# A change to a kernel

A Trainium2 kernel in raw Bass. Each change is traced through the code before it is run; then its result is given, and at the end why.

## The inputs

The reference program's inputs, by name, type and shape:

~~~text
x: float32 [16, 256, 512]
ctx_2048: float32 [16, 256, 512]
g_xattn: float32 [1]
g_ffn: float32 [1]
L0_xattn_time_decay: float32 [512]
L0_xattn_time_first: float32 [512]
L0_ffn_W1: float32 [2048, 512]
L0_ffn_W2: float32 [512, 2048]
L0_ffn_W3: float32 [2048, 512]
~~~

## The kernel

This version passes the check below.

~~~python
from contextlib import ExitStack
import numpy as np
import concourse.bass as bass
from concourse import mybir
F32 = mybir.dt.float32
F16 = mybir.dt.float16
BF16 = mybir.dt.bfloat16
I32 = mybir.dt.int32
ALU = mybir.AluOpType
ACT = mybir.ActivationFunctionType
P = 128
B, T, D, H = 16, 256, 512, 2048
TOK = 512
NB = TOK // T
CHUNKS = B * T // TOK
RUNS = CHUNKS + 1
KT = D // P
SLOTS = H // P
LAG = 2
HBUF = 4
EPS = 1e-5
F16_MAX = 65504.0
RSQRT_MAGIC = float(0x5F3759DF)
NEWTON = 3
LN_STEPS = 2 + 3 * NEWTON
WP = 4
PW = H // WP
FLYS = (3, 2, 2, 3)
STAT_STEP = [(0, 1), (2, 0), (11, 1), (13, 0)]
FRONT1_END = 11
SPLIT_SLOT = {1: 6, 2: 7, 4: 8, 6: 9, 8: 10, 10: 11}
LO_ON_VECTOR = (2, 3, 4, 5, 7, 9, 11)
def flamingo_block(nc, x_in, v_in, tdf_in, gx_in, gf_in, w1_in, w3_in, w2_in, had_in, out):
    with ExitStack() as ctx:
        def sb(name, shape, dt):
            return ctx.enter_context(nc.sbuf_tensor(name, shape, dt))
        def ps(name, shape):
            return ctx.enter_context(nc.psum_tensor(name, shape, F32))
        def sem(name):
            return ctx.enter_context(nc.semaphore(name))
        w1h, w1l = sb("w1h", [P, WP, KT, PW], F16), sb("w1l", [P, WP, KT, PW], BF16)
        w3h, w3l = sb("w3h", [P, WP, KT, PW], F16), sb("w3l", [P, WP, KT, PW], BF16)
        w2h, w2l = sb("w2h", [P, KT, SLOTS, P], F16), sb("w2l", [P, KT, SLOTS, P], BF16)
        xin = sb("xin", [P, KT, TOK], F32)
        v = sb("v", [P, KT, TOK], F32)
        x1 = sb("x1", [P, 2, KT, TOK], F32)
        xc = sb("xc", [P, KT, TOK], F32)
        ea = sb("ea", [P, KT, TOK], F32)
        eb = sb("eb", [P, KT, TOK], F32)
        bv = sb("bv", [P, KT, TOK], F32)
        psum2 = sb("psum2", [P, 2, TOK], F32)
        var_eps = sb("var_eps", [P, TOK], F32)
        rstd = sb("rstd", [P, TOK], F32)
        newton_tmp = sb("newton_tmp", [P, TOK], F32)
        xn = sb("xn", [P, 2, KT * TOK], F32)
        xnh = [xn[:, par, 0:KT * TOK // 2].bitcast(F16).rearrange("p (k n) -> p k n", k=KT)
               for par in range(2)]
        xnl = [xn[:, par, KT * TOK // 2:].bitcast(BF16).rearrange("p (k n) -> p k n", k=KT)
               for par in range(2)]
        work = sb("work", [P, 9 * TOK], F32)
        th = work[:, 0:2 * TOK].rearrange("p (b n) -> p b n", b=2)
        hf = work[:, 2 * TOK:4 * TOK].rearrange("p (b n) -> p b n", b=2)
        hh = work[:, 4 * TOK:6 * TOK].bitcast(F16).rearrange("p (b n) -> p b n", b=HBUF)
        hl = work[:, 6 * TOK:8 * TOK].bitcast(BF16).rearrange("p (b n) -> p b n", b=HBUF)
        ug = work[:, 8 * TOK:9 * TOK]
        had = sb("hadamard", [P, 2, P], F32)
        ones = sb("ones", [P, P], F32)
        cc = sb("cc", [P, 6, KT], F32)
        td, tf, exp_td, decay, bias_a, bias_b = (cc[:, i, :] for i in range(6))
        gt = sb("gt", [P, 4], F32)
        def last_pieces(w):
            return w[:, WP // 2:, :, :].rearrange("p a k n -> p (a k n)").bitcast(F32)
        raw = [x1[:, 1, :, :].rearrange("p k n -> p (k n)"), xn[:, 1, :],
               work[:, 0:4 * TOK], work[:, 4 * TOK:8 * TOK]]
        fw = [(last_pieces(w3h), last_pieces(w3l)), (last_pieces(w1h), last_pieces(w1l))]
        po = ps("po", [P, KT, TOK])
        pg = ps("pg", [P, TOK])
        pl = ps("pl", [P, TOK])
        pst = ps("pst", [P, 2, TOK])
        x_half, v_half = ([sem(f"{name}_half{h}") for h in range(2)] for name in "xv")
        x_loaded, v_loaded = sem("x_loaded"), sem("v_loaded")
        const_loaded, had_loaded = sem("const_loaded"), sem("had_loaded")
        raw_loaded = [sem(f"raw_loaded{i}") for i in range(4)]
        out_stored = [sem("out_stored0"), sem("out_stored1")]
        ones_set, biases = sem("ones_set"), sem("biases")
        cst_exp, cst_tanh, cst_decay = sem("cst_exp"), sem("cst_tanh"), sem("cst_decay")
        had_mm = sem("had_mm")
        had_read = sem("had_read")
        fly_add, fly_sub = sem("fly_add"), sem("fly_sub")
        raw_hi, raw_clamped = sem("raw_hi"), sem("raw_clamped")
        raw_lo_vector, raw_lo_pool = sem("raw_lo_vector"), sem("raw_lo_pool")
        pair_sum, chan_sum = sem("pair_sum"), sem("chan_sum")
        stat = sem("stat")
        centred, squared, normed = sem("centred"), sem("squared"), sem("normed")
        newton = sem("newton")
        exp_a, exp_b = sem("exp_a"), sem("exp_b")
        weighed = sem("weighed")
        scan_b, scan_a = sem("scan_b"), sem("scan_a")
        num_done, den_done = sem("num_done"), sem("den_done")
        rec_done, y_done, x1_done = sem("rec_done"), sem("y_done"), sem("x1_done")
        xn_hi, xn_lo = sem("xn_hi"), sem("xn_lo")
        gate, lin, down = sem("gate"), sem("lin"), sem("down")
        tanhed, gated, hidden = sem("tanhed"), sem("gated"), sem("hidden")
        hid_hi, hid_lo = sem("hid_hi"), sem("hid_lo")
        final = sem("final")
        down_tail, tail_stored = sem("down_tail"), sem("tail_stored")
        def wait(eng, s, count):
            if not isinstance(count, int) or count > 0:
                eng.wait_ge(s, count)
        class Run:
            def __init__(self, r, par=0, turn=0):
                self.r, self.par, self.turn = r, par, turn
                self.half = isinstance(r, int) and r < 2
                self.cols = slice(r * T, r * T + T) if self.half else slice(0, TOK)
                self.n = T if self.half else TOK
                self.batches = (r,) if self.half else range(NB)
            def previous(self):
                return Run(0) if self.half else Run(self.r - 1, 1 - self.par)
            def tile(self, j):
                return self.r * SLOTS + (j + 1)
            def downs(self, j):
                if self.half and self.r == 0:
                    return j + 1
                return self.r * SLOTS + (j + 1 - LAG)
            def nth(self, k, of):
                return self.r * of + (k + 1)
        def run_loop(eng, body, last=RUNS - 1):
            with eng.Fori(0, (last - 2) // 2) as i:
                for k in range(2):
                    body(Run(i * 2 + (2 + k), 1 - k, i))
        def front_steps(run, j):
            if not run.half:
                ahead = Run(run.r + 1, 1 - run.par, run.turn)
                return [(ahead, j)]
            at, start, end = run.r * SLOTS + j, FRONT1_END + 1, 2 * SLOTS - 1
            return ([(Run(1), e) for e in range(SLOTS) if e * FRONT1_END // (SLOTS - 1) == at] +
                    [(Run(2, 1), e) for e in range(SLOTS)
                     if start + e * (end - start) // (SLOTS - 1) == at])
        pieces = [("w1", 0), ("w3", 0)] + [("w2", q) for q in range(KT)]
        pieces += [(w, p) for p in range(1, WP) for w in ("w1", "w3")]
        W2_0, LATE = 2, 2 + KT
        place = [2, 3] + [0, 1] * (len(pieces) // 2 - 1)
        loads = [place[:n + 1].count(place[n]) for n in range(len(pieces))]
        parts = {"w1": (w1h, w1l), "w3": (w3h, w3l), "w2": (w2h, w2l)}
        def wait_split(eng, n):
            on_vector = sum(m < n for m in LO_ON_VECTOR)
            wait(eng, raw_lo_vector, on_vector)
            wait(eng, raw_lo_pool, n - on_vector)
        def hi_of(n):
            return parts[pieces[n][0]][0][:, pieces[n][1], :, :].rearrange("p a b -> p (a b)")
        def lo_of(n):
            return parts[pieces[n][0]][1][:, pieces[n][1], :, :].rearrange("p a b -> p (a b)")
        def split_source(n):
            q = n - W2_0
            return fw[q % 2][FLYS[q] % 2] if pieces[n][0] == "w2" else raw[place[n]]
        def weights_lo(eng, n, done):
            eng.wait_ge(raw_clamped, n + 1)
            eng.tensor_tensor(lo_of(n), split_source(n), hi_of(n), ALU.subtract).then_inc(done, 1)
        def butterfly(eng, q, stage, op, half, done):
            if stage == 0:
                eng.wait_ge(had_read, KT * q + KT)
                if q >= 2:
                    wait_split(eng, W2_0 + q - 1)
            else:
                eng.wait_ge(fly_add, sum(FLYS[:q]) + stage)
                eng.wait_ge(fly_sub, sum(FLYS[:q]) + stage)
            src, dst = (fw[q % 2][(stage + i) % 2] for i in range(2))
            inner = P << (FLYS[q] - 1 - stage)
            a = src.rearrange("p (o h i) -> p o h i", h=2, i=inner)
            b = dst.rearrange("p (o h i) -> p o h i", h=2, i=inner)
            eng.tensor_tensor(b[:, :, half, :], a[:, :, 0, :], a[:, :, 1, :], op).then_inc(done, 1)
        block = ctx.enter_context(nc.Block())
        @block.sync
        def _(sp):
            raw_in = {"w1": w1_in, "w3": w3_in, "w2": w2_in}
            def load_weights(n):
                if W2_0 + 2 <= n < LATE + 2:
                    sp.wait_ge(had_mm, KT * (n - W2_0 - 1))
                elif n >= LATE + 2:
                    wait_split(sp, n - 1)
                w, p = pieces[n]
                sp.dma_start(raw[place[n]], raw_in[w][p]).then_inc(raw_loaded[place[n]], 16)
            def load_half(dst, src, half, loaded):
                cols = slice(half * T, half * T + T)
                sp.dma_start(dst[:, :, cols], src[0][:, :, cols]).then_inc(loaded[half], 16)
            def load(c):
                sp.wait_ge(x1_done, c * KT + KT)
                sp.dma_start(xin[:, :, :], x_in[c]).then_inc(x_loaded, 16)
                sp.wait_ge(num_done, c * KT + KT)
                sp.dma_start(v[:, :, :], v_in[c]).then_inc(v_loaded, 16)
            def store(c, par):
                sp.wait_ge(final, c * KT + KT)
                sp.dma_start(out[c], x1[:, par, :, :]).then_inc(out_stored[par], 16)
            def steady(run):
                store(run.r - 2, 1 - run.par)
                load(run.r + 1)
            load_half(xin, x_in, 0, x_half)
            load_weights(0)
            sp.dma_start(cc[:, 0:2, :], tdf_in).then_inc(const_loaded, 16)
            sp.dma_start(gt[:, 0:1], gx_in.partition_broadcast(P)).then_inc(const_loaded, 16)
            sp.dma_start(gt[:, 1:2], gf_in.partition_broadcast(P)).then_inc(const_loaded, 16)
            sp.dma_start(had[:, :, :], had_in).then_inc(had_loaded, 16)
            load_weights(W2_0)
            load_weights(1)
            load_half(v, v_in, 0, v_half)
            load_weights(W2_0 + 1)
            load_half(xin, x_in, 1, x_half)
            load_half(v, v_in, 1, v_half)
            for n in range(W2_0 + 2, LATE):
                load_weights(n)
            for n in range(LATE, len(pieces)):
                load_weights(n)
            load(1)
            load(2)
            run_loop(sp, steady, last=RUNS - 3)
            steady(Run(RUNS - 3, 1))
            store(CHUNKS - 3, 1)
            store(CHUNKS - 2, 0)
            for d in range(KT):
                sp.wait_ge(final, CHUNKS * KT - KT + d + 1)
                sp.dma_start(out[CHUNKS - 1][:, d, :], x1[:, 1, d, :]).then_inc(tail_stored, 16)
            sp.wait_ge(out_stored[0], 16 * (CHUNKS // 2))
            sp.wait_ge(out_stored[1], 16 * (CHUNKS // 2 - 1))
            sp.wait_ge(tail_stored, 16 * KT)
        @block.tensor
        def _(pe):
            def statistic(run, k):
                bank = pst[:, k % 2, run.cols]
                if run.half:
                    if k == 0:
                        pe.wait_ge(x_half[run.r], 16)
                    elif k == 2:
                        pe.wait_ge(x1_done, run.nth(KT - 1, KT))
                    else:
                        pe.wait_ge(squared, run.nth(k // 2, 2))
                    src = (xin, eb, x1[:, 0, :, :], eb)[k][:, :, run.cols]
                    for t in range(KT):
                        mm = pe.matmul(bank, ones[:, :], src[:, t, :], start=(t == 0),
                                       stop=(t == KT - 1))
                    mm.then_inc(stat, 1)
                else:
                    pe.wait_ge(chan_sum, run.nth(k, 4) - 8)
                    if k % 2 == 0:
                        pe.wait_ge(centred, run.nth(k // 2, 2) - 1)
                    pe.matmul(bank, ones[:, :], psum2[:, 0, :], start=True, stop=True).then_inc(stat, 1)
            def hadamard(q, g):
                bits = KT - 1 if FLYS[q] == 2 else KT // 2
                n = W2_0 + q
                pe.wait_ge(raw_loaded[place[n]], 16 * loads[n])
                if True:
                    wait(pe, had_read, KT * (q - 1) + g + 1)
                    sources = [s for s in range(KT) if (s ^ g) & ~bits == 0]
                    for s in sources:
                        negated = bin(g & s & bits).count("1") % 2
                        mm = pe.matmul(po[:, g, :], had[:, negated, :],
                                       raw[place[n]][:, s * TOK:(s + 1) * TOK],
                                       start=(s == sources[0]), stop=(s == sources[-1]))
                    mm.then_inc(had_mm, 1)
            def up(run, j, wh, wl, bank, freed, done):
                wait(pe, freed, run.tile(j - 1))
                piece, col = j // (PW // P), j % (PW // P) * P
                for k in range(KT):
                    hi, lo = wh[:, piece, k, col:col + P], wl[:, piece, k, col:col + P]
                    nh, nl = xnh[run.par][:, k, run.cols], xnl[run.par][:, k, run.cols]
                    pe.matmul(bank[:, 0:run.n], hi, nh, start=(k == 0), stop=False)
                    pe.matmul(bank[:, 0:run.n], hi, nl, start=False, stop=False)
                    mm = pe.matmul(bank[:, 0:run.n], lo, nh, start=False, stop=(k == KT - 1))
                mm.then_inc(done, 1)
            def down_tile(run, j, d):
                b, first = j % HBUF, j == 0 and not (run.half and run.r == 1)
                acc, h, l = po[:, d, run.cols], hh[:, b, run.cols], hl[:, b, run.cols]
                pe.matmul(acc, w2h[:, d, j, :], h, start=first, stop=False, skip_group_check=True)
                pe.matmul(acc, w2h[:, d, j, :], l, start=False, stop=False, skip_group_check=True)
                return pe.matmul(acc, w2l[:, d, j, :], h, start=False, stop=(j == SLOTS - 1),
                                 skip_group_check=True)
            def down_product(run, j):
                pe.wait_ge(hid_hi, run.tile(j))
                pe.wait_ge(hid_lo, run.tile(j))
                for d in range(KT):
                    if j == 0 and not run.half:
                        pe.wait_ge(final, run.nth(d, KT) - 2 * KT)
                    mm = down_tile(run, j, d)
                mm.then_inc(down, 1)
            def ffn(run, front=True):
                pe.wait_ge(xn_hi, run.nth(0, 1))
                pe.wait_ge(xn_lo, run.nth(0, 1))
                for j in range(SLOTS):
                    steps = front_steps(run, j) if front else []
                    if run.half and run.r == 0:
                        if j % (PW // P) == 0:
                            wait_split(pe, LATE + 2 * (j * P // PW) if j else W2_0)
                        if j == LAG:
                            wait_split(pe, LATE)
                    up(run, j, w1h, w1l, pg, gated, gate)
                    for ahead, step in steps:
                        if (step, 0) in STAT_STEP:
                            statistic(ahead, STAT_STEP.index((step, 0)))
                    up(run, j, w3h, w3l, pl, hidden, lin)
                    for ahead, step in steps:
                        if (step, 1) in STAT_STEP:
                            statistic(ahead, STAT_STEP.index((step, 1)))
                    if j >= LAG:
                        down_product(run, j - LAG)
                    elif not run.half:
                        down_product(run.previous(), SLOTS - LAG + j)
            pe.wait_ge(ones_set, 1)
            statistic(Run(0), 0)
            statistic(Run(0), 1)
            pe.wait_ge(had_loaded, 16)
            for q in range(2):
                for g in range(KT):
                    hadamard(q, g)
            hadamard(2, 0)
            statistic(Run(0), 2)
            hadamard(2, 1)
            statistic(Run(0), 3)
            hadamard(2, 2)
            hadamard(2, 3)
            for g in range(KT):
                hadamard(3, g)
            ffn(Run(0))
            ffn(Run(1))
            run_loop(pe, ffn)
            last = Run(RUNS - 1, 1)
            ffn(last, front=False)
            for d in range(KT):
                for j in range(SLOTS - LAG, SLOTS):
                    pe.wait_ge(hid_hi, last.tile(j))
                    pe.wait_ge(hid_lo, last.tile(j))
                    mm = down_tile(last, j, d)
                mm.then_inc(down_tail, 1)
        @block.scalar
        def _(act):
            def squares(run, k):
                act.wait_ge(centred, run.nth(k, 2))
                act.activation(eb[:, :, run.cols], xc[:, :, run.cols], ACT.Square).then_inc(squared, 1)
            def exps(run, e, bias, done):
                act.wait_ge(normed, run.nth(0, 2))
                for k in range(KT):
                    act.activation(e[:, k, run.cols], xc[:, k, run.cols], ACT.Exp,
                                   bias=bias[:, k:k + 1]).then_inc(done, 1)
            def norm_hi(run):
                act.wait_ge(normed, run.nth(1, 2))
                if not run.half:
                    act.wait_ge(lin, run.tile(-1) - SLOTS)
                act.copy(xnh[run.par][:, :, run.cols], xc[:, :, run.cols]).then_inc(xn_hi, 1)
            def tanh(run, j):
                act.wait_ge(gate, run.tile(j))
                wait(act, gated, run.tile(j - 2))
                act.activation(th[:, j % 2, 0:run.n], pg[:, 0:run.n], ACT.Tanh,
                               scale=0.5).then_inc(tanhed, 1)
            def weights_hi(n):
                if pieces[n][0] == "w2":
                    flown = sum(FLYS[:n - W2_0 + 1])
                    act.wait_ge(fly_add, flown)
                    act.wait_ge(fly_sub, flown)
                else:
                    act.wait_ge(raw_loaded[place[n]], 16 * loads[n])
                if n == LATE + 2:
                    wait_split(act, LATE)
                act.copy(hi_of(n), split_source(n)).then_inc(raw_hi, 1)
            def read_hadamard(q):
                if q >= 2:
                    act.wait_ge(fly_add, sum(FLYS[:q - 1]))
                    act.wait_ge(fly_sub, sum(FLYS[:q - 1]))
                    if FLYS[q - 2] % 2 == 0:
                        wait_split(act, W2_0 + q - 1)
                for g in range(KT):
                    act.wait_ge(had_mm, KT * q + g + 1)
                    act.mul(fw[q % 2][0][:, g * TOK:(g + 1) * TOK], po[:, g, :],
                            float(0.5 / np.sqrt(H))).then_inc(had_read, 1)
            def front_step(run, step):
                if step == 0:
                    squares(run, 0)
                elif step == 3:
                    exps(run, ea, bias_a, exp_a)
                    exps(run, eb, bias_b, exp_b)
                elif step == 11:
                    squares(run, 1)
                elif step == 14:
                    norm_hi(run)
            def ffn(run, front=True):
                for j in range(SLOTS):
                    tanh(run, j)
                    if run.half and run.r == 0:
                        if j == 0:
                            weights_hi(LATE - 1)
                        if j in SPLIT_SLOT:
                            weights_hi(SPLIT_SLOT[j])
                    for ahead, step in front_steps(run, j) if front else []:
                        front_step(ahead, step)
            act.wait_ge(const_loaded, 48)
            act.activation(exp_td, td, ACT.Exp).then_inc(cst_exp, 1)
            act.activation(gt[:, 2:4], gt[:, 0:2], ACT.Tanh).then_inc(cst_tanh, 1)
            act.wait_ge(cst_exp, 1)
            act.activation(decay, exp_td, ACT.Exp, scale=-1.0).then_inc(cst_decay, 1)
            act.wait_ge(biases, 2)
            weights_hi(0)
            squares(Run(0), 0)
            weights_hi(1)
            read_hadamard(0)
            exps(Run(0), eb, bias_b, exp_b)
            exps(Run(0), ea, bias_a, exp_a)
            read_hadamard(1)
            squares(Run(0), 1)
            weights_hi(2)
            read_hadamard(2)
            norm_hi(Run(0))
            weights_hi(3)
            weights_hi(4)
            read_hadamard(3)
            ffn(Run(0))
            ffn(Run(1))
            run_loop(act, ffn)
            ffn(Run(RUNS - 1, 1), front=False)
        @block.vector
        def _(dve):
            def centre(run, k):
                dve.wait_ge(stat, run.nth(2 * k, 4))
                if k == 0:
                    wait(dve, xn_hi, run.r)
                    wait(dve, xn_lo, run.r)
                else:
                    dve.wait_ge(x1_done, run.nth(KT - 1, KT))
                src = (xin if k == 0 else x1[:, run.par, :, :])[:, :, run.cols]
                mean = pst[:, 0:1, run.cols].to_broadcast([P, KT, run.n])
                dve.tensor_tensor(xc[:, :, run.cols], src, mean, ALU.subtract).then_inc(centred, 1)
            def rsqrt(run, k):
                base = run.r * (2 * LN_STEPS)
                at = k * LN_STEPS
                ve, rs, nt = (buf[:, 0:run.n] for buf in (var_eps, rstd, newton_tmp))
                dve.wait_ge(stat, run.nth(2 * k + 1, 4))
                dve.tensor_scalar(ve, pst[:, 1, run.cols], EPS, None, ALU.add).then_inc(newton, 1)
                dve.wait_ge(newton, base + (at + 1))
                dve.tensor_scalar(rs.bitcast(I32), ve.bitcast(I32), -0.5, RSQRT_MAGIC,
                                  ALU.mult, ALU.add).then_inc(newton, 1)
                for s in range(NEWTON):
                    step = at + 2 + 3 * s
                    dve.wait_ge(newton, base + step)
                    dve.tensor_tensor(nt, rs, rs, ALU.mult).then_inc(newton, 1)
                    dve.wait_ge(newton, base + (step + 1))
                    dve.scalar_tensor_tensor(out=nt, in0=nt, scalar=-0.5, in1=ve,
                                             op0=ALU.mult, op1=ALU.mult).then_inc(newton, 1)
                    dve.wait_ge(newton, base + (step + 2))
                    dve.scalar_tensor_tensor(out=rs, in0=nt, scalar=1.5, in1=rs,
                                             op0=ALU.add, op1=ALU.mult).then_inc(newton, 1)
            def normalise(run, k):
                dve.wait_ge(newton, run.nth(k, 2) * LN_STEPS)
                dve.wait_ge(squared, run.nth(k, 2))
                scale = rstd[:, 0:run.n].unsqueeze(1).to_broadcast([P, KT, run.n])
                dve.tensor_tensor(xc[:, :, run.cols], xc[:, :, run.cols], scale,
                                  ALU.mult).then_inc(normed, 1)
            def weigh(run):
                if run.half:
                    dve.wait_ge(v_half[run.r], 16)
                else:
                    dve.wait_ge(v_loaded, run.r * 16 - 16)
                cols = run.cols
                dve.wait_ge(exp_b, run.nth(KT - 1, KT))
                dve.tensor_tensor(bv[:, :, cols], eb[:, :, cols], v[:, :, cols],
                                  ALU.mult).then_inc(weighed, 1)
                dve.wait_ge(exp_a, run.nth(KT - 1, KT))
                dve.tensor_tensor(v[:, :, cols], ea[:, :, cols], v[:, :, cols],
                                  ALU.mult).then_inc(weighed, 1)
            def scan(run, buf, done):
                dve.wait_ge(weighed, run.nth(1, 2))
                for k in range(KT):
                    for b in run.batches:
                        seq = buf[:, k, b * T:(b + 1) * T]
                        last = dve.tensor_tensor_scan(seq, decay[:, k:k + 1].to_broadcast([P, T]), seq,
                                                      0.0, ALU.mult, ALU.add)
                    last.then_inc(done, 1)
            def reciprocal(run, k):
                dve.wait_ge(den_done, run.nth(k, KT))
                dve.reciprocal(eb[:, k, run.cols], eb[:, k, run.cols]).then_inc(rec_done, 1)
            def residual(run, k):
                dve.wait_ge(y_done, run.nth(k, KT))
                if k == 0 and not run.half:
                    wait_split(dve, len(pieces))
                dve.scalar_tensor_tensor(out=x1[:, run.par, k, run.cols], in0=bv[:, k, run.cols],
                                         scalar=gt[:, 2:3], in1=xin[:, k, run.cols], op0=ALU.mult,
                                         op1=ALU.add).then_inc(x1_done, 1)
            def norm_lo(run):
                dve.wait_ge(xn_hi, run.nth(0, 1))
                dve.tensor_tensor(xnl[run.par][:, :, run.cols], xc[:, :, run.cols],
                                  xnh[run.par][:, :, run.cols], ALU.subtract).then_inc(xn_lo, 1)
            def gate_times(run, j):
                wait(dve, hidden, run.tile(j - 1))
                dve.wait_ge(tanhed, run.tile(j))
                dve.scalar_tensor_tensor(out=ug[:, 0:run.n], in0=th[:, j % 2, 0:run.n], scalar=1.0,
                                         in1=pg[:, 0:run.n], op0=ALU.add,
                                         op1=ALU.mult).then_inc(gated, 1)
            def times_lin(run, j):
                dve.wait_ge(lin, run.tile(j))
                dve.wait_ge(gated, run.tile(j))
                wait(dve, hid_lo, run.tile(j - 2))
                dve.tensor_tensor(hf[:, j % 2, run.cols], ug[:, 0:run.n], pl[:, 0:run.n],
                                  ALU.mult).then_inc(hidden, 1)
            def hidden_hi(run, j):
                if not run.half or j >= HBUF:
                    dve.wait_ge(down, run.downs(j - HBUF))
                dve.wait_ge(hidden, run.tile(j))
                dve.tensor_scalar(hh[:, j % HBUF, run.cols], hf[:, j % 2, run.cols], F16_MAX, -F16_MAX,
                                  ALU.min, ALU.max).then_inc(hid_hi, 1)
            def finish(c, par, d, done, count):
                dve.wait_ge(done, count)
                dve.scalar_tensor_tensor(out=x1[:, par, d, :], in0=po[:, d, :], scalar=gt[:, 3:4],
                                         in1=x1[:, par, d, :], op0=ALU.mult,
                                         op1=ALU.add).then_inc(final, 1)
            def clamp(n):
                dve.wait_ge(raw_hi, n + 1)
                dve.tensor_scalar(hi_of(n), hi_of(n), F16_MAX, -F16_MAX, ALU.min,
                                  ALU.max).then_inc(raw_clamped, 1)
            def sums(q, stage):
                butterfly(dve, q, stage, ALU.add, 0, fly_add)
            def front_step_early(run, step):
                if step == 3:
                    normalise(run, 0)
                if 7 <= step <= 10:
                    reciprocal(run, step - 7)
                if step == 14:
                    normalise(run, 1)
            def front_step_late(run, step):
                if step == 0:
                    centre(run, 0)
                elif step == 2:
                    rsqrt(run, 0)
                elif step == 4:
                    weigh(run)
                elif step == 5:
                    scan(run, ea, scan_b)
                elif step == 6:
                    scan(run, v, scan_a)
                    if not isinstance(run.r, int):
                        dve.wait_ge(out_stored[run.par], run.turn * 16 + 16)
                elif 7 <= step <= 10:
                    residual(run, step - 7)
                elif step == 11:
                    centre(run, 1)
                elif step == 13:
                    rsqrt(run, 1)
                elif step == 14:
                    norm_lo(run)
            def ffn(run, front=True):
                for j in range(SLOTS):
                    steps = front_steps(run, j) if front else []
                    if j == LAG and not run.half:
                        for d in range(KT):
                            finish(run.r - 2, 1 - run.par, d, down, run.downs(-1))
                    gate_times(run, j)
                    if j > 0:
                        hidden_hi(run, j - 1)
                    elif not run.half or run.r > 0:
                        hidden_hi(run.previous(), SLOTS - 1)
                    if run.half and run.r == 0 and j in SPLIT_SLOT:
                        clamp(SPLIT_SLOT[j])
                    for ahead, step in steps[:1]:
                        front_step_early(ahead, step)
                    times_lin(run, j)
                    if run.half and run.r == 0 and j == 0:
                        for stage in range(FLYS[-1]):
                            sums(KT - 1, stage)
                        clamp(LATE - 1)
                        weights_lo(dve, LATE - 1, raw_lo_vector)
                    for ahead, step in steps[:1]:
                        front_step_late(ahead, step)
                    for ahead, step in steps[1:]:
                        front_step_early(ahead, step)
                        front_step_late(ahead, step)
                    if run.half and run.r == 0 and SPLIT_SLOT.get(j) in LO_ON_VECTOR:
                        weights_lo(dve, SPLIT_SLOT[j], raw_lo_vector)
            dve.memset(ones[:, :], 1.0 / D).then_inc(ones_set, 1)
            dve.wait_ge(const_loaded, 48)
            dve.tensor_scalar(bias_a, tf, -1.0, 0.0, ALU.mult, ALU.min).then_inc(biases, 1)
            dve.tensor_scalar(bias_b, tf, 0.0, None, ALU.min).then_inc(biases, 1)
            dve.wait_ge(cst_tanh, 1)
            dve.wait_ge(cst_decay, 1)
            a = Run(0)
            centre(a, 0)
            clamp(0)
            rsqrt(a, 0)
            normalise(a, 0)
            clamp(1)
            sums(0, 0)
            weigh(a)
            scan(a, ea, scan_b)
            scan(a, v, scan_a)
            for k in range(KT):
                reciprocal(a, k)
            sums(0, 1)
            for k in range(KT):
                residual(a, k)
            sums(0, 2)
            centre(a, 1)
            sums(1, 0)
            sums(1, 1)
            rsqrt(a, 1)
            normalise(a, 1)
            clamp(2)
            norm_lo(a)
            weights_lo(dve, 2, raw_lo_vector)
            sums(2, 0)
            clamp(3)
            weights_lo(dve, 3, raw_lo_vector)
            sums(2, 1)
            clamp(4)
            weights_lo(dve, 4, raw_lo_vector)
            ffn(a)
            ffn(Run(1))
            run_loop(dve, ffn)
            last = Run(RUNS - 1, 1)
            ffn(last, front=False)
            hidden_hi(last, SLOTS - 1)
            for d in range(KT):
                finish(CHUNKS - 1, 1, d, down_tail, d + 1)
        @block.gpsimd
        def _(pool):
            def channel_sum(run, k):
                if k == 0:
                    pool.wait_ge(x_loaded, run.r * 16 - 16)
                elif k == 2:
                    pool.wait_ge(x1_done, run.nth(KT - 1, KT))
                else:
                    pool.wait_ge(squared, run.nth(k // 2, 2))
                pool.wait_ge(stat, run.nth(k, 4) - 1)
                src = (xin[:, :, :], eb[:, :, :], x1[:, run.par, :, :], eb[:, :, :])[k]
                pool.tensor_tensor(psum2[:, :, :], src[:, 0:2, :], src[:, 2:4, :],
                                   ALU.add).then_inc(pair_sum, 1)
                pool.wait_ge(pair_sum, run.nth(k, 4) - 8)
                pool.tensor_tensor(psum2[:, 0, :], psum2[:, 0, :], psum2[:, 1, :],
                                   ALU.add).then_inc(chan_sum, 1)
            def add_state(run, k, term, state, scanned, done):
                pool.wait_ge(scanned, run.nth(k, KT))
                t = term[:, k, run.cols].rearrange("p (b t) -> p b t", t=T)
                s = state[:, k, run.cols].rearrange("p (b t) -> p b t", t=T)
                pool.tensor_tensor(t[:, :, 1:T], t[:, :, 1:T], s[:, :, 0:T - 1], ALU.add)
                pool.tensor_tensor(t[:, :, 0:1], t[:, :, 0:1], s[:, :, 0:1],
                                   ALU.add).then_inc(done, 1)
            def quotient(run, k):
                pool.wait_ge(rec_done, run.nth(k, KT))
                pool.wait_ge(num_done, run.nth(k, KT))
                pool.tensor_tensor(bv[:, k, run.cols], bv[:, k, run.cols], eb[:, k, run.cols],
                                   ALU.mult).then_inc(y_done, 1)
            def hidden_lo(run, j):
                if not run.half or j >= HBUF:
                    pool.wait_ge(down, run.downs(j - HBUF))
                pool.wait_ge(hid_hi, run.tile(j))
                pool.tensor_tensor(hl[:, j % HBUF, run.cols], hf[:, j % 2, run.cols],
                                   hh[:, j % HBUF, run.cols], ALU.subtract).then_inc(hid_lo, 1)
            def differences(q, stage):
                butterfly(pool, q, stage, ALU.subtract, 1, fly_sub)
            def front_step(run, step):
                if step == 0 and not run.half:
                    channel_sum(run, 0)
                elif step == 1 and not run.half:
                    channel_sum(run, 1)
                elif step == 6:
                    for k in range(KT):
                        add_state(run, k, eb, ea, scan_b, den_done)
                elif step == 7:
                    for k in range(KT):
                        add_state(run, k, bv, v, scan_a, num_done)
                    quotient(run, 0)
                elif 8 <= step <= 10:
                    quotient(run, step - 7)
                    if step == 10 and not run.half:
                        channel_sum(run, 2)
                elif step == 12 and not run.half:
                    channel_sum(run, 3)
            def ffn(run, front=True):
                for j in range(SLOTS):
                    if run.half and run.r == 0 and j == 0:
                        for stage in range(FLYS[-1]):
                            differences(KT - 1, stage)
                    for ahead, step in front_steps(run, j) if front else []:
                        front_step(ahead, step)
                    if run.half and run.r == 0 and j in SPLIT_SLOT and SPLIT_SLOT[j] not in LO_ON_VECTOR:
                        weights_lo(pool, SPLIT_SLOT[j], raw_lo_pool)
                    if j > 0:
                        hidden_lo(run, j - 1)
                    elif not run.half or run.r > 0:
                        hidden_lo(run.previous(), SLOTS - 1)
            a = Run(0)
            weights_lo(pool, 0, raw_lo_pool)
            weights_lo(pool, 1, raw_lo_pool)
            differences(0, 0)
            for k in range(KT):
                add_state(a, k, eb, ea, scan_b, den_done)
            for k in range(KT):
                add_state(a, k, bv, v, scan_a, num_done)
            for k in range(KT):
                quotient(a, k)
            differences(0, 1)
            differences(0, 2)
            for q in range(1, KT - 1):
                for stage in range(FLYS[q]):
                    differences(q, stage)
            ffn(a)
            ffn(Run(1))
            run_loop(pool, ffn)
            last = Run(RUNS - 1, 1)
            ffn(last, front=False)
            hidden_lo(last, SLOTS - 1)
def kernel(x, ctx_2048, g_xattn, g_ffn, L0_xattn_time_decay, L0_xattn_time_first,
           L0_ffn_W1, L0_ffn_W2, L0_ffn_W3):
    import concourse.bacc as bacc
    from concourse.bass_utils import run_bass_kernel_spmd
    def chunked(a):
        return np.ascontiguousarray(
            np.asarray(a).reshape(CHUNKS, TOK, KT, P).transpose(0, 3, 2, 1))
    def up_layout(w):
        return np.ascontiguousarray(
            np.asarray(w).reshape(WP, PW, KT, P).transpose(0, 3, 2, 1).reshape(WP, P, KT * PW))
    w2 = np.asarray(L0_ffn_W2).reshape(KT, P, SLOTS, P).transpose(0, 3, 2, 1).reshape(KT, P, SLOTS * P)
    per_channel = np.stack([np.asarray(L0_xattn_time_decay).reshape(KT, P).T,
                            np.asarray(L0_xattn_time_first).reshape(KT, P).T], axis=1)
    had = np.ones((1, 1), np.float32)
    while had.shape[0] < P:
        had = np.block([[had, had], [had, -had]])
    arrays = {
        "x_t": chunked(x), "ctx_t": chunked(ctx_2048), "tdf": np.ascontiguousarray(per_channel),
        "gx": np.asarray(g_xattn), "gf": np.asarray(g_ffn),
        "w1_t": up_layout(L0_ffn_W1), "w3_t": up_layout(L0_ffn_W3), "w2_t": np.ascontiguousarray(w2),
        "had_in": np.ascontiguousarray(np.stack([had, -had], axis=1)),
    }
    nc = bacc.Bacc("TRN2", target_bir_lowering=False, num_devices=1)
    args = [nc.dram_tensor(name, a.shape, F32, kind="ExternalInput").ap() for name, a in arrays.items()]
    out = nc.dram_tensor("out_t", (CHUNKS, P, KT, TOK), F32, kind="ExternalOutput").ap()
    flamingo_block(nc, *args, out)
    got = run_bass_kernel_spmd(nc, [arrays], core_ids=[0]).results[0]["out_t"]
    return np.asarray(got).transpose(0, 3, 2, 1).reshape(B, T, D)
~~~

## The check

Each version is built for the chip and then run in the instruction-level simulator with its race detector on. The run must end, and the outputs must be finite and agree with the reference within bounds. A version can fail by a data race, a semaphore race, a deadlock, NaN or inf, wrong values, a read of memory that it has not written, or a refusal by the build. The simulator fills memory that was never written with NaN and refuses most reads of bytes that still belong to an earlier tile.

## Change 1, to the kernel above

~~~diff
--- before.py
+++ after.py
@@ -16,7 +16,7 @@
 RUNS = CHUNKS + 1
 KT = D // P
 SLOTS = H // P
-LAG = 2
+LAG = 3
 HBUF = 4
 EPS = 1e-5
 F16_MAX = 65504.0
@@ -116,6 +116,8 @@
                 self.batches = (r,) if self.half else range(NB)
             def previous(self):
                 return Run(0) if self.half else Run(self.r - 1, 1 - self.par)
+            def bank_cols(self, j):
+                return slice(j % 2 * T, j % 2 * T + T) if self.half else slice(0, TOK)
             def tile(self, j):
                 return self.r * SLOTS + (j + 1)
             def downs(self, j):
@@ -257,14 +259,15 @@
                                        start=(s == sources[0]), stop=(s == sources[-1]))
                     mm.then_inc(had_mm, 1)
             def up(run, j, wh, wl, bank, freed, done):
-                wait(pe, freed, run.tile(j - 1))
+                cols = run.bank_cols(j)
+                wait(pe, freed, run.tile(j - 2 if run.half else j - 1))
                 piece, col = j // (PW // P), j % (PW // P) * P
                 for k in range(KT):
                     hi, lo = wh[:, piece, k, col:col + P], wl[:, piece, k, col:col + P]
                     nh, nl = xnh[run.par][:, k, run.cols], xnl[run.par][:, k, run.cols]
-                    pe.matmul(bank[:, 0:run.n], hi, nh, start=(k == 0), stop=False)
-                    pe.matmul(bank[:, 0:run.n], hi, nl, start=False, stop=False)
-                    mm = pe.matmul(bank[:, 0:run.n], lo, nh, start=False, stop=(k == KT - 1))
+                    pe.matmul(bank[:, cols], hi, nh, start=(k == 0), stop=False)
+                    pe.matmul(bank[:, cols], hi, nl, start=False, stop=False)
+                    mm = pe.matmul(bank[:, cols], lo, nh, start=False, stop=(k == KT - 1))
                 mm.then_inc(done, 1)
             def down_tile(run, j, d):
                 b, first = j % HBUF, j == 0 and not (run.half and run.r == 1)
@@ -347,7 +350,7 @@
             def tanh(run, j):
                 act.wait_ge(gate, run.tile(j))
                 wait(act, gated, run.tile(j - 2))
-                act.activation(th[:, j % 2, 0:run.n], pg[:, 0:run.n], ACT.Tanh,
+                act.activation(th[:, j % 2, 0:run.n], pg[:, run.bank_cols(j)], ACT.Tanh,
                                scale=0.5).then_inc(tanhed, 1)
             def weights_hi(n):
                 if pieces[n][0] == "w2":
@@ -488,13 +491,13 @@
                 wait(dve, hidden, run.tile(j - 1))
                 dve.wait_ge(tanhed, run.tile(j))
                 dve.scalar_tensor_tensor(out=ug[:, 0:run.n], in0=th[:, j % 2, 0:run.n], scalar=1.0,
-                                         in1=pg[:, 0:run.n], op0=ALU.add,
+                                         in1=pg[:, run.bank_cols(j)], op0=ALU.add,
                                          op1=ALU.mult).then_inc(gated, 1)
             def times_lin(run, j):
                 dve.wait_ge(lin, run.tile(j))
                 dve.wait_ge(gated, run.tile(j))
                 wait(dve, hid_lo, run.tile(j - 2))
-                dve.tensor_tensor(hf[:, j % 2, run.cols], ug[:, 0:run.n], pl[:, 0:run.n],
+                dve.tensor_tensor(hf[:, j % 2, run.cols], ug[:, 0:run.n], pl[:, run.bank_cols(j)],
                                   ALU.mult).then_inc(hidden, 1)
             def hidden_hi(run, j):
                 if not run.half or j >= HBUF:
~~~

### Trace

1. The diff, hunk by hunk.
- `LAG` 2 → 3: touches `Run.downs`, the `j == LAG` wait in the PE `ffn`, the placing of `down_product`, the PE tail loop, and the `finish` point in the DVE `ffn`; semaphores `down`, `final`, `down_tail`.
- New `bank_cols(j)`: columns 0:256 or 256:512 by `j % 2` for half runs (r = 0, 1), 0:512 otherwise.
- `up`: writes `bank[:, cols]` of `pg`/`pl`; for half runs the wait on `freed` (`gated` or `hidden`) moves from `tile(j - 1)` to `tile(j - 2)`.
- `tanh`: reads `pg[:, run.bank_cols(j)]`.
- `gate_times`, `times_lin`: read `pg` and `pl` at `bank_cols(j)`.

2. Bank layout. `pg = ps("pg", [P, TOK])` is 512 fp32 per partition, 2048 bytes. `pl` has the same size. `po` takes 4 banks, `pg` 1, `pl` 1, `pst` 2, total 8, all that PSUM has; each of `pg` and `pl` is exactly one bank. The two halves that `bank_cols` selects are bytes 0–1023 and 1024–2047 of one bank, on all 128 partitions, so on all four quadrants.

3. Operands. Shapes match: `th[:, j % 2, 0:256]` against `pg[:, cols]` of 256 columns; each DVE instruction still has one PSUM input. Each half is written by `up(run, j)` with `start=(k == 0)` before the waits on `gate` and `lin` at `run.tile(j)` release the readers. No unwritten read here.

4. PE on `pg`, run 0, where `tile(j) = j + 1`. The wait on `gated` is now `tile(j - 2) = j - 1`, and `wait` drops a count that is not positive.
- j = 0: count −1, no wait; writes `pg[:, 0:256]`, `gate` becomes 1. Then `up` for w3 writes `pl[:, 0:256]`, `lin` becomes 1.
- j = 1: count 0, no wait; writes `pg[:, 256:512]`. In the passing code this waited for `gated >= 1`.
- j = 8: waits `gated >= 7`, that is `gate_times(run, 6)`.
- j = 15: waits `gated >= 14`.
The same half is safe against overwrite: tile j − 2 used it, and `gated` at `tile(j - 2)` follows both `tanh` (through `tanhed`) and `gate_times` of that tile.

5. Is PE's write of tile 1 ordered against the readers of tile 0 in the same bank? `tanh(run, 0)` waits `gate >= 1` and reads `pg[:, 0:256]` on ScalarE; `gate_times(run, 0)` waits `tanhed >= 1` and reads it on VectorE. Between `up(0, w1)` and `up(1, w1)` PE issues `up(0, w3)`, whose wait on `hidden` has count −1 and is dropped. The `wait_split` lines fire at `j % 4 == 0` and at `j == LAG`, now 3, so not at j = 1. `front_steps` for run 0, j = 0: `e * 11 // 15 == 0` gives e = 0, 1; `(0, 1)` is in `STAT_STEP`, so `statistic(Run(1), 0)` runs, and it waits only on `x_half[1]`, a DMA. `down_product` is skipped for a half run with j < LAG. Nothing from ScalarE or VectorE about tile 0 reaches PE before it writes `pg[:, 256:512]`. The readers do not wait for that write either. The Trainium skill, page "PSUM — Partial Sum Buffer", states that two engines on one bank and quadrant collide even when their columns are disjoint, and that PSUM is to be guarded by bank rather than by address. The write of tile 1 and the two reads of tile 0 are unordered accesses to one bank.

6. The same on `pl`. `up(1, w3)` waits `hidden >= 0`, dropped, and writes `pl[:, 256:512]`; `times_lin(run, 0)` reads `pl[:, 0:256]` after `lin >= 1`, `gated >= 1`. Again no order in either direction. For later j the down product waits `hid_hi` at `tile(j - 3)`, which says nothing of tile j − 1. The conflict repeats for every j of runs 0 and 1.

7. Written-bits. `start=True` of tile j clears bits over the whole bank but not data. Tile j − 1's group in that bank was issued completely before, and matmuls complete in program order, so its sum is finished. Values are not harmed by this.

8. Boundary from run 1 to run 2. Run 2, j = 0, waits `gated >= tile(-1) = 32`, all of run 1's tiles; full-bank writes are closed by that line. Run 0 to run 1: run 1, j = 0, waits `gated >= 15` (run 0, tile 14, columns 0:256) and writes 0:256, while tile 15 of run 0 is still read from 256:512: same-bank conflict once more.

9. `down` counts with LAG = 3. Runs 0 and 1 issue `down_product` for j − 3, tiles 0–12, 13 each. A full run first issues tiles 13–15 of `previous()`. For half runs `elif not run.half` skips this, so tiles 13–15 of run 0 need a check: run 1 is half, so at j < 3 it issues nothing for run 0. In the passing code the same branch would drop tiles 14, 15 of run 0, unless `run.half` differs. Run 2's `previous()` is `Run(1, ...)` with `r = 1` when `r` is an int, but inside `Fori` `r` is an expression, so `Run(self.r - 1)` is not half and covers columns 0:512. The last tiles of both halves are therefore issued together in run 2. This needs `hh`/`hl` slots of run 0's tiles 13–15 (slots 1, 2, 3, columns 0:256) intact; run 1 writes columns 256:512 only. Intact. Count: after run 1, `down` = 26; run 2 adds 3, then its tile j gives 30 + j; `downs(j) = 32 + j + 1 - 3 = 30 + j`. Matches. Run 1 tile j gives 14 + j; formula 16 + j − 2 = 14 + j. Matches.

10. Deadlock with LAG = 3, HBUF = 4? `hidden_hi(run, j - 1)` in DVE slot j waits for the down of tile j − 5, issued by PE in slot j − 2. PE slot j needs `hid_hi` of tile j − 3, made in DVE slot j − 2. No cycle. For run 2, `hidden_hi(run, 0)` waits `downs(-4) = 26`, met; slot 0 was last read by tile 12. `hidden_hi(run, 1)` waits 27, previous tile 13, slot 1. Correct. `finish` at DVE j = 3 waits `downs(-1) = 29`, issued in PE slot 2; PE slot 3 runs both `up` calls (`gated`, `hidden` of tile 2, made in DVE slot 2) and then waits `final`, which `finish` gives at the head of DVE slot 3. Closed. `wait_split(pe, LATE)` at j = 3 still precedes the first down product. The tail loop over j = 13–15 keeps one `down_tail` increment per d.

11. Weighing. The LAG change keeps its counts and raises no cycle. The loosened wait leaves PE writes and ScalarE/VectorE reads of one PSUM bank unordered from j = 1 of run 0, on every schedule as a matter of missing order. Byte ranges are disjoint, so a pass needs a detector that goes by address only; the check lists bank conflicts. The forecast is a PSUM bank conflict on `pg`, met first at `up(run 0, j = 1)` against `tanh(run, 0)`.

Verdict before the run: it fails with a data race (chance of passing: 10 in 100).

### Result

The version failed with a data race.

~~~text
PsumBankConflict: PSUM bank conflict (core 0): Activation READ(pg) and the earlier PE WRITE(pg) both use PSUM bank 4, partitions 0-31, and nothing orders them: the earlier instruction is PE instruction #104 and engine Activation is only synchronized with PE instructions through #76.
Prior Instruction I-315 :  PE Matmult out=[dt.float32@pg_set+256:[[512, 128], [1, 256]]] in=[dt.float16@xn_set+1536:[[8192, 128], [1, 256]], dt.bfloat16@w1l_set+1664:[[8192, 128], [1, 128]]] start_tensor_calc=False stop_tensor_calc=True tile_size=(128, 128) tile_position=(0, 0)  update:S[gate]++1
Current Instruction I-3730 : ACT Activation wait:S[gate]>=1 out=[dt.float32@work_set:[[4608, 128], [1, 256]]] in=[dt.float32@pg_set:[[512, 128], [1, 256]], 0, 0.5, 0] func=ActivationFunctionType.Tanh  update:S[tanhed]++1
~~~

## Why change 1 failed

Another version passed the same check. Against the failing version (the hunks that bear on the fault; 2 others are left out):

~~~diff
--- before.py
+++ after.py
@@ -116,8 +116,6 @@
                 self.batches = (r,) if self.half else range(NB)
             def previous(self):
                 return Run(0) if self.half else Run(self.r - 1, 1 - self.par)
-            def bank_cols(self, j):
-                return slice(j % 2 * T, j % 2 * T + T) if self.half else slice(0, TOK)
             def tile(self, j):
                 return self.r * SLOTS + (j + 1)
             def downs(self, j):
@@ -259,15 +257,14 @@
                                        start=(s == sources[0]), stop=(s == sources[-1]))
                     mm.then_inc(had_mm, 1)
             def up(run, j, wh, wl, bank, freed, done):
-                cols = run.bank_cols(j)
-                wait(pe, freed, run.tile(j - 2 if run.half else j - 1))
+                wait(pe, freed, run.tile(j - 1))
                 piece, col = j // (PW // P), j % (PW // P) * P
                 for k in range(KT):
                     hi, lo = wh[:, piece, k, col:col + P], wl[:, piece, k, col:col + P]
                     nh, nl = xnh[run.par][:, k, run.cols], xnl[run.par][:, k, run.cols]
-                    pe.matmul(bank[:, cols], hi, nh, start=(k == 0), stop=False)
-                    pe.matmul(bank[:, cols], hi, nl, start=False, stop=False)
-                    mm = pe.matmul(bank[:, cols], lo, nh, start=False, stop=(k == KT - 1))
+                    pe.matmul(bank[:, 0:run.n], hi, nh, start=(k == 0), stop=False)
+                    pe.matmul(bank[:, 0:run.n], hi, nl, start=False, stop=False)
+                    mm = pe.matmul(bank[:, 0:run.n], lo, nh, start=False, stop=(k == KT - 1))
                 mm.then_inc(done, 1)
             def down_tile(run, j, d):
                 b, first = j % HBUF, j == 0 and not (run.half and run.r == 1)
@@ -350,7 +347,7 @@
             def tanh(run, j):
                 act.wait_ge(gate, run.tile(j))
                 wait(act, gated, run.tile(j - 2))
-                act.activation(th[:, j % 2, 0:run.n], pg[:, run.bank_cols(j)], ACT.Tanh,
+                act.activation(th[:, j % 2, 0:run.n], pg[:, 0:run.n], ACT.Tanh,
                                scale=0.5).then_inc(tanhed, 1)
             def weights_hi(n):
                 if pieces[n][0] == "w2":
@@ -491,13 +488,13 @@
                 wait(dve, hidden, run.tile(j - 1))
                 dve.wait_ge(tanhed, run.tile(j))
                 dve.scalar_tensor_tensor(out=ug[:, 0:run.n], in0=th[:, j % 2, 0:run.n], scalar=1.0,
-                                         in1=pg[:, run.bank_cols(j)], op0=ALU.add,
+                                         in1=pg[:, 0:run.n], op0=ALU.add,
                                          op1=ALU.mult).then_inc(gated, 1)
             def times_lin(run, j):
                 dve.wait_ge(lin, run.tile(j))
                 dve.wait_ge(gated, run.tile(j))
                 wait(dve, hid_lo, run.tile(j - 2))
-                dve.tensor_tensor(hf[:, j % 2, run.cols], ug[:, 0:run.n], pl[:, run.bank_cols(j)],
+                dve.tensor_tensor(hf[:, j % 2, run.cols], ug[:, 0:run.n], pl[:, 0:run.n],
                                   ALU.mult).then_inc(hidden, 1)
             def hidden_hi(run, j):
                 if not run.half or j >= HBUF:
~~~

`pg = ps("pg", [P, TOK])` is 512 fp32, one PSUM bank (bank 4 in the message). `bank_cols` puts tiles 0 and 1 of a half run in its two halves, and `up` waits only for `run.tile(j - 2 if run.half else j - 1)`. For run 0, j = 1, that count is 0 and `wait` drops it.

`tanh` of tile 0 (I-3730) waits `gate>=1`, which is PE #76: 16 statistic, 48 Hadamard and 12 `up` matmuls. PE continues with 12 (w3), 4 (`statistic(Run(1), 0)`) and 12 more to #104, I-315. It writes `pg_set+256` with `w1l_set+1664` = 3·512 + 128, so j = 1. Nothing orders the two instructions.

The deciding rule is in the Trainium skill, "PSUM — Partial Sum Buffer": two engines in one bank and quadrant collide even on disjoint columns. The message agrees with it.

The repair restores `wait(pe, freed, run.tile(j - 1))`, which holds tile j until `gate_times` of tile j − 1, itself behind `tanhed`. This is a cure, since the bank then has one user at a time. The return to `0:run.n` goes with it. The same wait orders `pl` through `hidden`, so the passing version lacks the `pl` conflict as well.

By the same page, a chip would raise `PSUM_COLLISION` and could read wrong data whenever the accesses overlap (not run).

The trace in hindsight. The forecast was right. Step 5 decided it and named the reported pair; the result settles step 11's doubt, since the detector goes by bank. Step 11's "the check lists bank conflicts" is false as printed: the check names a data race and other faults, but no bank conflict; only the message shows that one is caught.

Step 6 is false for `pl` at j = 1: "Again no order in either direction". `statistic(Run(1), 1)` precedes `up(1, w3)` and waits `squared >= 3`. That count follows `centred >= 3`, from the `centre` that stands after `times_lin(run, 0)` in VectorE's strict FIFO queue. So "repeats for every j" also overstates. The first unordered pair on `pl` is likely `up(2, w3)` against `times_lin(run, 1)` (not run).

The `down` counts of steps 9 and 10 recount correctly; the run stopped before it could confirm them.

To carry over. When a change double-buffers by splitting a PSUM tensor into column halves and loosens the writer's wait by one tile, check whether both halves lie in one 2 KiB bank on the same partitions. If they do, the matmul into one half must still be ordered against ScalarE and VectorE reads of the other.
